# A change to a kernel

A Trainium2 kernel in Tile for eight cores. Each change is traced through the code before it is run; then its result is given, and at the end why.

## The inputs

From the reference program:

~~~python
kernel_name = 'mk_decoder_postln_d1_seqx_r4_79042a'
~~~

The reference program's inputs, by name, type and shape, before any split over the cores:

~~~text
x: bfloat16 [2, 512, 1024]
ctx_4096: bfloat16 [2, 1024, 1024]
L0_attn_attn_qkvw: bfloat16 [1024, 3072]
L0_attn_attn_qkvb: bfloat16 [3072]
L0_attn_attn_ow: bfloat16 [1024, 1024]
L0_attn_attn_ob: bfloat16 [1024]
L0_xattn_x1_scale: bfloat16 [1]
L0_xattn_x1_zp: bfloat16 [1]
L0_xattn_x2_scale: bfloat16 [1]
L0_xattn_x2_zp: bfloat16 [1]
L0_ffn_W_base: bfloat16 [1024, 1024]
L0_ffn_b_base: bfloat16 [1024]
L0_ffn_W_router: bfloat16 [8, 1024]
L0_ffn_A: bfloat16 [8, 16, 1024]
L0_ffn_B: bfloat16 [8, 1024, 16]
~~~

## The kernel

This version passes the check below. Parts that the changes do not touch are left out, as marked.

~~~python
import random
import concourse.bass as bass
from concourse import mybir
from concourse.libnrt import PhysicalAddress, get_dma_mask_from_physical, logical_to_physical_core_id
from concourse.masks import make_identity
from concourse.kernels.custom_comms.mesh import (
    tile_mesh_allgather_device,
    tile_mesh_alltoall_device,
)
ALL = ("core_a", "core_b", "hbm")
GROUPS = [list(range(8))]
def input_shard_spec():
    return {
        "x": ("core_a", None, None),
        "ctx_4096": ("core_a", None, None),
        "L0_ffn_W_base": (ALL, None),
        "L0_ffn_A": (None, None, ALL),
        "L0_ffn_B": (None, ALL, None),
    }
dt = mybir.dt
A = mybir.AluOpType
F = mybir.ActivationFunctionType
AX = mybir.AxisListType
E = mybir.EngineType
BF, F32 = dt.bfloat16, dt.float32
HD = 32
SM = 1.0 / 32.0**0.5
NORM2_MAX = 420.0
class Plan:
    def __init__(self, free, switch=0.1):
        self.free = free
        self.switch = switch
        self.ops = []
    def add(self, eng, cost, fn, *deps, lag=None, tail=0.0, at=0.0, mode="full"):
        ends = mode if isinstance(mode, tuple) else (mode, mode)
        self.ops.append(dict(eng=eng, cost=cost, fn=fn, deps=deps, lag=lag, tail=tail, at=at, out=[], mode=ends))
        n = len(self.ops) - 1
        for d in deps:
            self.ops[d]["out"].append(n)
        return n
    def lag(self, a, b):
        if a["lag"] is not None:
            return a["lag"]
        if a["eng"] == "pe":
            return 0.0 if b["eng"] == "pe" else 0.2
        return 0.14
    def prepare(self):
        ops = self.ops
        for o in reversed(ops):
            o["path"] = o["cost"] + max([self.lag(o, ops[n]) + ops[n]["path"] for n in o["out"]] + [o["tail"]])
            o["wait"] = [(d, self.lag(ops[d], o)) for d in o["deps"]]
    def place(self, noise):
        ops = self.ops
        busy = {e: [] for e in self.free}
        starts = [0.0] * len(ops)
        ends = [0.0] * len(ops)
        prio = [0.0] * len(ops)
        for n in reversed(range(len(ops))):
            prio[n] = max([ops[n]["path"] + noise[n]] + [prio[k] + 1e-6 for k in ops[n]["out"]])
        for n in sorted(range(len(ops)), key=lambda n: -prio[n]):
            o = ops[n]
            start = max(o["at"], self.free[o["eng"]])
            for d, lag in o["wait"]:
                start = max(start, ends[d] + lag)
            cost, slots = o["cost"], busy[o["eng"]]
            where = len(slots)
            for i, (a, b) in enumerate(slots):
                if start + cost <= a:
                    where = i
                    break
                if b > start:
                    start = b
            starts[n], ends[n] = start, start + cost
            slots.insert(where, (start, ends[n]))
        return starts
    def timed(self, starts):
        ops = self.ops
        order = sorted(range(len(ops)), key=lambda n: (starts[n], -ops[n]["cost"], n))
        free = dict(self.free)
        real = [0.0] * len(ops)
        ends = [0.0] * len(ops)
        mode = "full"
        last = 0.0
        for n in order:
            o = ops[n]
            start = max(o["at"], free[o["eng"]])
            for d, lag in o["wait"]:
                start = max(start, ends[d] + lag)
            end = start + o["cost"]
            if o["eng"] == "pe":
                if o["mode"][0] != mode:
                    end += self.switch
                mode = o["mode"][1]
            real[n], ends[n] = start, end
            free[o["eng"]] = end
            last = max(last, end + o["tail"])
        return last, sum(real) / len(real), order, real, ends
    def improve(self, seed, tries):
        ops, rng = self.ops, random.Random(seed)
        noise = [0.0] * len(ops)
        best = self.timed(self.place(noise))
        for _ in range(tries):
            scale = rng.choice((0.1, 0.4, 1.0))
            share = rng.choice((0.03, 0.1, 0.3))
            new = [x + rng.uniform(-scale, scale) if rng.random() < share else x for x in noise]
            got = self.timed(self.place(new))
            if got[:2] <= best[:2]:
                best, noise = got, new
        for _ in range(3 * tries):
            scale = rng.choice((0.2, 0.6, 1.5))
            share = rng.choice((0.01, 0.03, 0.1))
            starts = [x + rng.uniform(-scale, scale) if rng.random() < share else x for x in best[3]]
            for n, o in enumerate(ops):
                for d in o["deps"]:
                    if starts[n] <= starts[d]:
                        starts[n] = starts[d] + 1e-6
            got = self.timed(starts)
            if got[:2] <= best[:2]:
                best = got
        return best
    def run(self, filler=None, tries=0, seeds=1):
        self.prepare()
        best = min((self.improve(seed, tries) for seed in range(seeds)), key=lambda got: got[:2])
        last = self.free["pe"]
        for n in best[2]:
            o = self.ops[n]
            if o["eng"] == "pe":
                if filler:
                    filler(best[3][n] - last)
                last = best[4][n]
            o["fn"]()
def kernel(tc, ins, outs):
    nc = tc.nc
    out = outs[0]
    x = ins["x"][0]
    with (
        tc.sbuf_pool(name="c", bufs=1) as cp,
        tc.sbuf_pool(name="st", bufs=2) as sp,
        tc.sbuf_pool(name="s1", bufs=1) as s1,
        tc.psum_pool(name="misc", bufs=1) as pm,
    ):
        pool_s = tc.psum_pool(name="big", bufs=3)
        pb = pool_s.__enter__()
        pc = [None]
        pid = nc.partition_id()
        own = pid % 4
        bat4 = (pid // 4) * 4
        def T(shape, dtype, name):
            return cp.tile(shape, dtype, name=name)
        nc.scalar.preload_act_table_set("natural_log_exp_and_others")
        wz = T([128, 512], BF, "wz")
        nc.vector.memset(wz[:], 0.0)
        w = T([128, 8, 3, 256], BF, "w")
        qw = ins["L0_attn_attn_qkvw"].rearrange("(k p) (t c) -> p k t c", p=128, t=3)
        xT = T([128, 8, 512], BF, "xT")
        def load_w(eng, t, h):
            k4 = slice(h * 4, h * 4 + 4)
            eng.dma_start(out=w[:, k4, t, :], in_=qw[:, k4, t, bass.ds(own * 256, 256)])
        def load_xT(c, n=2, eng=nc.sync):
            eng.dma_start_transpose(out=xT[:, c : c + n, :], in_=x[:, c * 128 : (c + n) * 128])
        for h in range(2):
            for t in range(2):
                load_w(nc.scalar, t, h)
        qb = T([4, 128], BF, "qb")
        qbr = ins["L0_attn_attn_qkvb"].rearrange("(t g p) -> t g p", t=3, g=8)
        for t in range(2):
            nc.scalar.dma_start(out=qb[2 * t : 2 * t + 2, :], in_=qbr[t, bass.ds(own * 2, 2), :])
        sc = T([128, 4], BF, "sc")
        load_xT(0, 3)
        load_xT(3, 3)
        load_xT(6, 1)
        load_xT(7, 1)
        nc.sync.dma_start(out=w[:, :, 2, :], in_=qw[:, :, 2, bass.ds(own * 256, 256)])
        vb = T([128, 256], BF, "vb")
        nc.sync.dma_start(
            out=vb[:],
            in_=ins["L0_attn_attn_qkvb"]
            .rearrange("(o t c) -> o t c", o=1, t=3)[:, 2, bass.ds(own * 256, 256)]
            .to_broadcast([128, 256]),
        )
        for i, n in enumerate(("x1_scale", "x1_zp", "x2_scale", "x2_zp")):
            nc.sync.dma_start(
                out=sc[:, i : i + 1],
                in_=ins["L0_xattn_" + n].rearrange("(o c) -> o c", o=1).to_broadcast([128, 1]),
            )
        GW = [T([128, 8, 256], BF, f"GW{i}") for i in range(4)]
        GAB = T([128, 8, 256], BF, "GAB")
        gs = T([128, 1280], BF, "gs")
        nc.sync.dma_start_transpose(
            out=gs[:, 0:1024].rearrange("p (k o) -> p k o", k=8), in_=ins["L0_ffn_W_base"][:, :]
        )
        ident = T([128, 128], BF, "ident")
        make_identity(nc, ident[:])
        ow = T([128, 8, 1024], BF, "ow")
        owr = ins["L0_attn_attn_ow"].rearrange("(k p) n -> p k n", p=128)
        ctx = T([128, 8, 1024], BF, "ctx")
        cr = ins["ctx_4096"][0].rearrange("(k p) n -> p k n", p=128)
        b8 = T([128, 2, 128], BF, "b8")
        nc.gpsimd.memset(b8[:], 0.0)
        am = T([128, 128], BF, "am")
        bm = T([128, 8, 16], BF, "bm")
        wr = T([8, 1024], BF, "wr")
        for k in range(0, 8, 2):
            nc.sync.dma_start(out=ctx[:, k : k + 2], in_=cr[:, k : k + 2])
        nc.sync.dma_start(out=am[:], in_=ins["L0_ffn_A"].rearrange("e r d -> (e r) d"))
        nc.sync.dma_start(out=wr[:], in_=ins["L0_ffn_W_router"][:, :])
        nc.sync.dma_start(out=bm[:], in_=ins["L0_ffn_B"].rearrange("e o r -> o e r"))
        nc.sync.dma_start(out=b8[0:8, 0, :], in_=ins["L0_attn_attn_ob"].rearrange("(j c) -> j c", j=8))
        nc.sync.dma_start(out=b8[0:8, 1, :], in_=ins["L0_ffn_b_base"].rearrange("(j c) -> j c", j=8))
        for k in range(0, 8, 2):
            nc.sync.dma_start(out=ow[:, k : k + 2], in_=owr[:, k : k + 2])
        mean = T([128, 128], BF, "mean")
        nc.vector.memset(mean[:], 1.0 / 1024.0)
        sel = T([128, 8, 64], BF, "sel")
        hsel = T([128, 4], BF, "hsel")
        nc.vector.memset(hsel[:], 0.0)
        for h in range(4):
            nc.vector.memset(hsel[h * 32 : h * 32 + 32, h : h + 1], 1.0)
        onef = T([128, 1], F32, "onef")
        nc.vector.memset(onef[:], 1.0)
        va = T([128, 4, 8, 33], BF, "va")
        nc.vector.memset(va[:, :, :, 32:33], 1.0)
        ya = [
            ctx[:, 4 * u : 4 * u + 4].rearrange("p k n -> p (k n)").rearrange("p (r f) -> p r f", r=8) for u in range(2)
        ]
        qbf = T([128, 2, 2], F32, "qbf")
        scf = T([128, 4], F32, "scf")
        inv = T([128, 4], F32, "inv")
        ss = T([128, 6], F32, "ss")
        nc.vector.memset(ss[:, 5:6], 1e-5)
        def scale_constants():
            nc.vector.tensor_copy(out=scf[:], in_=sc[:])
            nc.vector.reciprocal(out=inv[:], in_=scf[:])
            nc.vector.tensor_tensor(out=ss[:, 0:1], in0=inv[:, 0:1], in1=inv[:, 2:3], op=A.mult)
            nc.vector.tensor_scalar(
                out=ss[:, 1:2], in0=ss[:, 0:1], scalar1=ss[:, 0:1], scalar2=1e-5, op0=A.mult, op1=A.mult
            )
            nc.vector.tensor_scalar(out=ss[:, 2:3], in0=scf[:, 1:2], scalar1=-1.0, scalar2=None, op0=A.mult)
            nc.vector.tensor_scalar(out=ss[:, 3:4], in0=scf[:, 3:4], scalar1=-1.0, scalar2=None, op0=A.mult)
        qT = T([128, 2, 512], BF, "qT")
        kT = T([128, 2, 512], BF, "kT")
        qk = (qT, kT)
        def proj_qk(g):
            if g:
                ps = [pm.tile([128, 512], F32, name=n)[:] for n in ("m0", "m1")]
            else:
                ps = [pb.tile([128, 512], F32, name="S")[:] for _ in range(2)]
            def evacuate_q():
                for u in range(2):
                    nc.vector.tensor_scalar(
                        out=qT[:, g, u * 256 : u * 256 + 256].rearrange("p (i t) -> p i t", i=4),
                        in0=ps[0].rearrange("p (i u t) -> p u i t", u=2, i=4)[:, u],
                        scalar1=qbf[:, 0, g : g + 1],
                        scalar2=None,
                        op0=A.add,
                    )
            order = [(kt, t) for kt in range(8) for t in range(2)]
            if g:
                order.sort(key=lambda n: n[1])
            for kt, t in order:
                nc.tensor.matmul(
                    ps[t],
                    lhsT=w[:, kt, t, g * 128 : g * 128 + 128],
                    rhs=xT[:, kt, :],
                    start=kt == 0,
                    stop=kt == 7,
                )
                if g and kt == 7 and t == 0:
                    evacuate_q()
                yield
            if not g:
                evacuate_q()
            for h in range(2):
                c = slice(h * 256, h * 256 + 256)
                if g == 0:
                    nc.scalar.activation(
                        out=kT[:, g, c], in_=ps[1][:, c], func=F.Identity, bias=qbf[:, 1, g : g + 1]
                    )
                else:
                    nc.vector.tensor_scalar(
                        out=kT[:, g, c], in0=ps[1][:, c], scalar1=qbf[:, 1, g : g + 1], scalar2=None, op0=A.add
                    )
        def proj_v(jp):
            ps = pm.tile([128, 2, 256], F32, name=("m0", "m1")[jp])
            for jj in range(2):
                j = jp * 2 + jj
                for kt in range(8):
                    nc.tensor.matmul(
                        ps[:, jj, :],
                        lhsT=xT[:, kt, j * 128 : j * 128 + 128],
                        rhs=w[:, kt, 2, :],
                        start=kt == 0,
                        stop=kt == 7,
                    )
                    if kt % 2:
                        yield
            nc.vector.tensor_tensor(
                out=va[:, jp * 2 : jp * 2 + 2, :, 0:32],
                in0=ps[:].rearrange("p j (h d) -> p j h d", h=8),
                in1=vb[:].rearrange("p (h d) -> p h d", h=8).unsqueeze(1).to_broadcast([128, 2, 8, 32]),
                op=A.add,
            )
        pT = [T([128, 8, 4, 256], BF, f"pT{u}") for u in range(2)]
        cn = [T([128, 2, 2, 4, 32], BF, f"cn{u}") for u in range(2)]
        def queries(g, u):
            return qT[:, g, u * 256 : u * 256 + 256]
        def scores(u, g):
            for jp in range(2):
                S = [pb.tile([128, 2, 2, 256], F32, name="S") for _ in range(2)]
                for jj in range(2):
                    for h in range(4):
                        j = jp * 2 + jj
                        r = slice(h * 32, h * 32 + 32)
                        nc.tensor.matmul(
                            S[h // 2][:, h % 2, jj, :],
                            lhsT=kT[r, g, j * 128 : j * 128 + 128],
                            rhs=queries(g, u)[r],
                            start=True,
                            stop=True,
                        )
                for hp in range(2):
                    h0 = g * 4 + hp * 2
                    nc.scalar.activation(
                        out=pT[u][:, h0 : h0 + 2, jp * 2 : jp * 2 + 2, :], in_=S[hp][:], func=F.Exp, scale=SM
                    )
                yield
        def pv(u, g):
            pt = pm.tile([128, 2, 4, 33], F32, name=("m0", "m1")[g])
            n = 0
            for jp in range(2):
                for hp in range(2):
                    for hh in range(2):
                        for jj in range(2):
                            for qc in range(2):
                                h = hp * 2 + hh
                                j = jp * 2 + jj
                                nc.tensor.matmul(
                                    pt[:, qc, h, :],
                                    lhsT=pT[u][:, g * 4 + h, j, qc * 128 : qc * 128 + 128],
                                    rhs=va[:, j, g * 4 + h, :],
                                    start=n == 0,
                                    stop=j == 3,
                                    skip_group_check=True,
                                )
                                n += 1
                    if hp:
                        yield
            rd = sp.tile([128, 2, 4, 1], F32, name="rd")
            nc.vector.reciprocal(out=rd[:], in_=pt[:, :, :, 32:33])
            nc.vector.tensor_tensor(
                out=cn[u][:, g], in0=pt[:, :, :, 0:32], in1=rd[:].to_broadcast([128, 2, 4, 32]), op=A.mult
            )
        def safe_attention(u):
            for g in range(2):
                for h in range(4):
                    for qc in range(2):
                        r = slice(h * 32, h * 32 + 32)
                        S = pc[0].tile([128, 512], F32, name="c10")
                        nc.tensor.matmul(
                            S[:], lhsT=queries(g, u)[r, qc * 128 : qc * 128 + 128], rhs=kT[r, g, :], start=True, stop=True
                        )
                        mx = sp.tile([128, 1], F32, name="fmx")
                        nc.vector.reduce_max(out=mx[:], in_=S[:], axis=AX.X)
                        nc.vector.tensor_scalar(out=mx[:], in0=mx[:], scalar1=-SM, scalar2=None, op0=A.mult)
                        p = sp.tile([128, 4, 128], BF, name="fp")
# ... lines 366 to 368 left out
                        tp = pc[0].tile([128, 4, 128], BF, name="c00")
                        for j in range(4):
                            nc.tensor.transpose(tp[:, j, :], p[:, j, :], ident[:])
                        fT = sp.tile([128, 4, 128], BF, name="fT")
                        nc.vector.tensor_copy(out=fT[:], in_=tp[:])
                        pt = pc[0].tile([128, 33], F32, name="s0")
                        for j in range(4):
                            nc.tensor.matmul(
                                pt[:], lhsT=fT[:, j, :], rhs=va[:, j, g * 4 + h, :], start=j == 0, stop=j == 3
                            )
                        rd = sp.tile([128, 1], F32, name="frd")
# ... lines 380 to 388 left out
        def pack_transpose(u):
            tp = pm.tile([128, 2, 2, 128], BF, name=("m1", "m0")[u])
            for g in range(2):
                for qc in range(2):
                    nc.tensor.transpose(tp[:, g, qc, :], cn[u][:, g, qc].rearrange("p h d -> p (h d)"), ident[:])
            return tp
        def pack_copy(u, tp):
            nc.vector.tensor_copy(
                out=cc_src[u][:, bass.ds(bat4, 4), 0:128].rearrange("p s (g t) -> p s g t", g=2),
                in_=tp[:].rearrange("p g c (i t) -> p (c i) g t", i=2),
            )
        def pack(u):
            pack_copy(u, pack_transpose(u))
        def exchange_send(u, cc=None):
            if cc is None:
                tile_mesh_alltoall_device(tc, cc_dst[u][:], cc_src[u][:], replica_groups=GROUPS, stream="safe")
            else:
                n = cc.remote_dma_broadcast_einops(
                    cc_dst[u][:], cc_src[u][:], remote_sem=cc.sems[u], rearrange="R P S F -> S P R F"
                )
                cc.wait_inc(cc.sems[u], n, acquire=[cc_dst[u][:]])
        def exchange_recv(u, eng):
            eng.tensor_copy(
                out=cT[u][:].rearrange("p (s g) t -> p s g t", g=2),
                in_=cc_dst[u][:, bass.ds(bat4, 4), 0:128].rearrange("p s (g t) -> p s g t", g=2),
            )
        def gather(cc, sem, dst, src):
            n = cc.remote_dma_broadcast_einops(dst, src, remote_sem=cc.sems[sem], repeat="R p f -> S p R f")
            cc.wait_inc(cc.sems[sem], n, acquire=[dst])
# ... lines 418 to 423 left out
                def phys(r):
                    return PhysicalAddress.from_phys(logical_to_physical_core_id(base + r, node), node_id=node)
# ... lines 426 to 448 left out
        def bank_pair(u, shape=(128, 4, 64)):
            return [pc[0].tile(list(shape), F32, name=f"c{u}{h}") for h in range(2)]
        def small(u):
            return pc[0].tile([128, 512], F32, name=f"s{u}")
        def add_means(mp, x):
            for k in range(8):
                nc.tensor.matmul(
                    mp,
                    lhsT=q2m[:, k : k + 1].to_broadcast([128, 128]),
                    rhs=x[:, k, :],
                    start=k == 0,
                    stop=k == 7,
                    skip_group_check=True,
                )
        def chain(P, u, src, q2_ready=(), m_ready=(), w_ready=(), ab_ready=(), b_ready=()):
            D = {}
            us = slice(u * 64, u * 64 + 64)
            mm = nc.tensor.matmul
            act, dve, pe = "act", "dve", "pe"
            def open_o():
                D["po"] = bank_pair(u)
            def resid_o(h):
                po = D["po"]
                for jj in range(4):
                    mm(
                        po[h][:, jj, :],
                        lhsT=ident[:],
                        rhs=xo[:, h * 4 + jj, us],
                        start=jj == 0,
                        stop=False,
                        skip_group_check=True,
                    )
                mm(po[h][:], lhsT=b8[:, 0, :], rhs=sel[:, H4[h], :], start=False, stop=False, skip_group_check=True)
            def weights(ps, wt, x, h, kts, last):
                for kt in kts:
                    for jj in range(4):
                        j = h * 4 + jj
                        mm(
                            ps[h][:, jj, :],
                            lhsT=wt[:, kt, j * 128 : j * 128 + 128],
                            rhs=x[:, kt, :],
                            start=last is None and kt == 0 and jj == 0,
                            stop=kt == last,
                            skip_group_check=True,
                        )
            rs = []
            for h in range(2):
                def f(h=h):
                    if h == 0:
                        open_o()
                    resid_o(h)
                rs.append(P.add(pe, 0.27, f, *rs))
            xp = s1.tile([128, 2, 8, 64], BF, name=f"xp{u}")
# ... lines 502 to 520 left out
            def stats():
                D["st"] = small(u)[:, 0:128].rearrange("p (a t) -> p a t", a=2)
                for kt in range(8):
                    mm(D["st"], lhsT=mean[:], rhs=xp[:, :, kt, :], start=kt == 0, stop=kt == 7)
            st = P.add(pe, 0.53, stats, *mom, prev, lag=0.2)
            m = s1.tile([128, 64], F32, name=f"m{u}")
            v = s1.tile([128, 64], F32, name=f"vr{u}")
            r = s1.tile([128, 64], F32, name=f"r{u}")
            t = s1.tile([128, 8, 64], F32, name=f"t{u}")
            y1 = s1.tile([128, 8, 64], F32, name=f"v{u}")
            q1u = s1.tile([128, 8, 64], dt.uint8, name=f"q1u{u}")
            q1 = s1.tile([128, 8, 64], BF, name=f"q1{u}")
            x1 = s1.tile([128, 8, 64], BF, name=f"x1{u}")
            x2 = s1.tile([128, 8, 64], BF, name=f"x2{u}")
            x2b = s1.tile([128, 8, 64], BF, name=f"x2b{u}")
            rb = r[:].unsqueeze(1).to_broadcast([128, 4, 64])
            mb = m[:].unsqueeze(1).to_broadcast([128, 4, 64])
            ms = P.add(act, 0.1, lambda: nc.scalar.activation(out=v[:], in_=D["st"][:, 0, :], func=F.Square), st)
            mc = P.add(act, 0.1, lambda: nc.scalar.copy(out=m[:], in_=D["st"][:, 0, :]), st)
# ... lines 540 to 581 left out
            def means():
                D["sm"] = small(u)
                add_means(D["sm"][:, 0:64], q1)
            def x_part(h, k):
                if h == 0 and k == 0:
                    D["px"] = bank_pair(u)
                weights(D["px"], q2, q1, h, range(k * 4, k * 4 + 4), None)
            def x_resid(h):
                for jj in range(4):
                    mm(
                        D["px"][h][:, jj, :],
                        lhsT=ident[:],
                        rhs=x1[:, h * 4 + jj, :],
                        start=False,
                        stop=True,
                        skip_group_check=True,
                    )
# ... lines 599 to 604 left out
            mz = s1.tile([128, 64], F32, name=f"mb{u}")
            xq = s1.tile([128, 8, 64], BF, name=f"xq{u}")
            mb2 = mz[:].unsqueeze(1).to_broadcast([128, 4, 64])
            mc = P.add(act, 0.1, lambda: nc.scalar.copy(out=mz[:], in_=D["sm"][:, 0:64]), me)
            var = ()
# ... lines 610 to 623 left out
                def vsum(h=h):
                    for kt in range(4 * h, 4 * h + 4):
                        mm(D["sm"][:, 64:128], lhsT=mean[:], rhs=xq[:, kt, :], start=kt == 0, stop=kt == 7)
# ... lines 627 to 643 left out
            def piece(j):
                return D["pf"][j // 2 % 2][j // 4 * 64 : j // 4 * 64 + 64, j % 2 * 128 : j % 2 * 128 + 128]
            def logits():
                D["lp"] = pm.tile([64, 8], F32, name="m1")
                for kt in range(8):
                    mm(D["lp"][:], lhsT=x2[:, kt, :], rhs=wrT[:, kt, :], start=kt == 0, stop=kt == 7)
            def lora_in():
                D["s3"] = small(u)
                for kt in range(8):
                    mm(D["s3"][:, 192:256], lhsT=GAB[:, kt, 0:128], rhs=x2[:, kt, :], start=kt == 0, stop=kt == 7)
            def resid(c):
                for j in (0, 4, 1, 5, 2, 6, 3, 7):
                    if j // 2 % 2 == c:
                        mm(piece(j), lhsT=x2b[:, j, :], rhs=ident[:], start=False, stop=False, skip_group_check=True)
            def ffn(c, kts):
                if c == 0 and kts[0] == 0:
# ... lines 660 to 671 left out
            def lora_out(c):
                for h in range(2):
                    mm(
                        D["pf"][c][h * 64 : h * 64 + 64, :],
                        lhsT=hw[:],
                        rhs=GAB[:, 4 * h + 2 * c : 4 * h + 2 * c + 2, 128:256],
                        start=False,
                        stop=True,
                        skip_group_check=True,
                    )
            xb = P.add(
                "pool",
                1.1,
                lambda: nc.gpsimd.tensor_tensor(
                    out=x2b[:], in0=x2[:], in1=bT[:].unsqueeze(2).to_broadcast([128, 8, 64]), op=A.add
                ),
                *x2s,
# ... lines 689 to 705 left out
            phs = s1.tile([128, 64], F32, name=f"phs{u}")
            m8 = s1.tile([64, 8], F32, name=f"m8{u}")
            nm = s1.tile([64, 1], F32, name=f"nm{u}")
            ex_ = s1.tile([64, 8], F32, name=f"ex{u}")
            cm = s1.tile([64, 8], F32, name=f"cm{u}")
            sm = s1.tile([64, 1], F32, name=f"sm{u}")
            rs_ = s1.tile([64, 1], F32, name=f"rs{u}")
            cmx = s1.tile([128, 8, 16], BF, name=f"cmx{u}")
            nc.gpsimd.memset(cmx[64:128], 0.0)
            hw = s1.tile([128, 64], BF, name=f"hw{u}")
# ... lines 716 to 735 left out
            n = P.add(
                dve,
                0.2,
                lambda: nc.vector.tensor_scalar(
                    out=cmx[0:64],
                    in0=cm[:].unsqueeze(2).to_broadcast([64, 8, 16]),
                    scalar1=rs_[:],
                    scalar2=None,
# ... lines 744 to 747 left out
            def expand():
                for h in range(2):
                    hs = slice(64 * h, 64 * h + 64)
                    mm(
                        D["s3"][hs, 256:320],
                        lhsT=cmx[:].rearrange("p e r -> p (e r)")[:, hs],
                        rhs=ident[:, 0:64],
                        start=True,
                        stop=True,
                        skip_group_check=True,
                    )
# ... lines 759 to 767 left out
            bn = s1.tile([128, 2, 6], F32, name=f"bn{u}")
            mv = s1.tile([128, 2], F32, name=f"mv{u}")
            m2 = s1.tile([128, 2], F32, name=f"m2{u}")
            lv = s1.tile([128, 1], F32, name=f"lv{u}")
            r3 = s1.tile([128, 1], F32, name=f"r3{u}")
            zc = s1.tile([128, 256], F32, name=f"zc{u}")
            nb = s1.tile([128, 1], F32, name=f"nb{u}")
            y = s1.tile([128, 512], BF, name=f"y{u}")
# ... lines 776 to 789 left out
            def pair_means():
                for h in range(2):
                    hs = slice(64 * h, 64 * h + 64)
                    mm(
                        D["s3"][hs, 320:322],
                        lhsT=pair[:, hs],
                        rhs=mv[:],
                        start=True,
                        stop=True,
                        skip_group_check=True,
                    )
            n = P.add(pe, 0.15, pair_means, n, lag=0.2, mode="half")
            e2 = P.add(dve, 0.07, lambda: nc.vector.tensor_copy(out=m2[:], in_=D["s3"][:, 320:322]), n)
            n = P.add(
                dve,
                0.13,
                lambda: nc.vector.scalar_tensor_tensor(
                    out=lv[:], in0=m2[:, 0:1], scalar=m2[:, 0:1], in1=m2[:, 1:2], op0=A.mult, op1=A.subtract
                ),
                e2,
            )
            if u:
                n1 = P.add(
                    dve,
                    0.39,
                    lambda: nc.vector.tensor_scalar(
                        out=zc[:], in0=D["pf"][0][:], scalar1=m2[:, 0:1], scalar2=None, op0=A.subtract
                    ),
                    e2,
                )
            n = P.add(
                act, 0.2, lambda: nc.scalar.activation(out=lv[:], in_=lv[:], func=F.Ln, bias=ss[:, 5:6], scale=-1.0), n
            )
            n = P.add(act, 0.1, lambda: nc.scalar.activation(out=r3[:], in_=lv[:], func=F.Exp, scale=-0.5), n)
            if not u:
                n1 = P.add(
                    dve,
                    0.13,
                    lambda: nc.vector.tensor_scalar(
                        out=nb[:], in0=m2[:, 0:1], scalar1=r3[:], scalar2=-1.0, op0=A.mult, op1=A.mult
                    ),
                    n,
                )
            def scaled(c):
                return lambda: nc.vector.tensor_scalar(
                    out=y[:, c * 256 : c * 256 + 256],
                    in0=D["pf"][c][:],
                    scalar1=m2[:, 0:1],
                    scalar2=r3[:],
                    op0=A.subtract,
                    op1=A.mult,
                )
            if u:
                y0 = P.add(
                    dve,
                    0.27,
                    lambda: nc.vector.tensor_scalar(
                        out=y[:, 0:256], in0=zc[:], scalar1=r3[:], scalar2=None, op0=A.mult
                    ),
                    n,
                    n1,
                )
                y1_ = P.add(dve, 0.45, scaled(1), y0, lag=-0.3)
            else:
                y0 = P.add(dve, 0.45, scaled(0), n, e2)
                y1_ = P.add(
                    act,
                    0.45,
                    lambda: nc.scalar.activation(
                        out=y[:, 256:512], in_=D["pf"][1][:], func=F.Identity, scale=r3[:], bias=nb[:]
                    ),
                    n1,
                )
            return y0, y1_
        orr = out.rearrange("b (i u t) f -> u t (b i) f", i=4, u=2)
        def store(u, h, c, r, src, eng=nc.sync):
            o = h.start * 8 + c.start
            eng.dma_start(out=orr[u][:, r, o : o + c.stop - c.start], in_=src)
        def run(gen):
            for _ in gen:
                pass
        sq = T([128, 2, 2, 512], BF, "sq")
        def squares(g, eng=nc.vector):
            for t in range(2):
                eng.tensor_tensor(out=sq[:, t, g], in0=qk[t][:, g], in1=qk[t][:, g], op=A.mult)
        def bound_check():
            n2 = pb.tile([128, 64], F32, name="S")
            for n in range(16):
                t, g, j = n // 8, n // 4 % 2, n % 4
                nc.tensor.matmul(
                    n2[:, n * 4 : n * 4 + 4],
                    lhsT=sq[:, t, g, j * 128 : j * 128 + 128],
                    rhs=hsel[:],
                    start=True,
                    stop=True,
                )
            big = T([128, 64], F32, "bigc")
            cnt = T([128, 1], F32, "cnt")
            nc.vector.tensor_scalar(
                out=big[:], in0=n2[:], scalar1=NORM2_MAX, scalar2=None, op0=A.is_gt, op1=A.add, accum_out=cnt[:]
            )
            nc.vector.tensor_copy(out=cc_src[1][:, :, 128:129], in_=cnt[:].unsqueeze(1).to_broadcast([128, 8, 1]))
        def quantise(k):
            nc.gpsimd.tensor_scalar(
                out=cu[:, k], in0=ctx[:, k], scalar1=inv[:, 2:3], scalar2=scf[:, 3:4], op0=A.mult, op1=A.add
            )
        def unbias(k):
            acc = q2s[:, k : k + 1]
            if k < 5:
                nc.vector.tensor_scalar(
                    out=q2[:, k], in0=cu[:, k], scalar1=ss[:, 3:4], scalar2=None, op0=A.add, op1=A.add, accum_out=acc
                )
            else:
                nc.scalar.activation(out=q2[:, k], in_=cu[:, k], func=F.Identity, bias=ss[:, 3:4], accum_out=acc)
        def share_transpose():
            tp = pm.tile([128, 3, 128], BF, name="m1")
            nc.tensor.transpose(tp[:, 0, :], am[:], ident[:])
            nc.tensor.transpose(tp[:, 2, 64:72], b8[0:8, 1, :], ident[0:8, 0:8])
            nc.tensor.transpose(tp[:, 1, :], bm[:].rearrange("o e r -> o (e r)"), ident[:])
            for k in range(8):
                nc.tensor.transpose(tp[:, 2, k * 8 : k * 8 + 8], wr[:, k * 128 : k * 128 + 128], ident[0:8, 0:8])
            return tp
        def share_copy(tp):
            nc.vector.tensor_copy(out=gs[:, 1024:1152], in_=tp[:, 0, :])
            nc.vector.tensor_scalar(out=gs[:, 1152:1280], in0=tp[:, 1, :], scalar1=2.0, scalar2=None, op0=A.mult)
            nc.vector.tensor_copy(out=bT[:], in_=tp[:, 2, 64:72])
            nc.vector.tensor_copy(out=wrT[:].rearrange("p k e -> p (k e)"), in_=tp[:, 2, 0:64])
        q2 = T([128, 8, 1024], BF, "q2")
        cu = T([128, 8, 1024], dt.uint8, "cu")
        q2s = T([128, 8], F32, "q2s")
        q2m = T([128, 8], dt.float16, "q2m")
        wrT = T([128, 8, 8], BF, "wrT")
        xo = T([128, 8, 128], BF, "xo")
        bT = T([128, 8], BF, "bT")
        with tc.manual_schedule(engines={E.PE, E.Pool, E.DVE, E.Activation}):
            wu = pb.tile([128, 512], F32, name="S")
            for _ in range(8):
                nc.tensor.matmul(wu[:], lhsT=wz[:, 0:128], rhs=wz[:], start=True, stop=True)
            def drain(gen, n):
                for _ in range(n):
                    next(gen, None)
            first = proj_qk(0)
            drain(first, 14)
            tp = pm.tile([128, 2, 2], BF, name="m1")
            nc.tensor.transpose(tp[:].rearrange("p t g -> p (t g)"), qb[:], ident[0:4, 0:4])
            nc.vector.tensor_copy(out=qbf[:], in_=tp[:])
            run(first)
            c1 = tc.collective(
                replica_groups=GROUPS,
                shared_outs=[cc_dst[0][:], cc_dst[1][:], GAB[:], *(g[:] for g in GW)],
                sems=7,
            )
            cc = c1.__enter__()
            def warm(n):
                t = pm.tile([128, 512], F32, name="m0")
                for _ in range(n):
                    nc.tensor.matmul(t[:], lhsT=ident[:], rhs=wz[:], start=True, stop=True)
            quads = [scores(0, 0), scores(1, 0), scores(0, 1), scores(1, 1)]
            qk1, v0, v1 = proj_qk(1), proj_v(0), proj_v(1)
            drain(qk1, 3)
            next(quads[0])
            nc.vector.tensor_copy(out=sel[:], in_=ident[:, 0:8].unsqueeze(2).to_broadcast([128, 8, 64]))
            nc.vector.tensor_copy(out=xo[:], in_=xT[:, :, bass.ds(own * 128, 128)])
            pair = T([128, 128], F32, "pair")
            for i in range(2):
                for k in range(2):
                    nc.vector.tensor_scalar(
                        out=pair[i * 64 : i * 64 + 64, k * 64 : k * 64 + 64],
                        in0=ident[i * 64 : i * 64 + 64, i * 64 : i * 64 + 64],
                        scalar1=0.5,
                        scalar2=None,
                        op0=A.mult,
                    )
            scale_constants()
            squares(0)
            for k in range(5):
                quantise(k)
            drain(qk1, 5)
            next(quads[0])
            drain(qk1, 5)
            next(quads[1])
            drain(qk1, 4)
            drain(v0, 2)
            unbias(0)
            next(quads[1])
            drain(v0, 5)
            unbias(1)
            next(quads[2])
            drain(v0, 2)
            unbias(2)
            drain(v1, 4)
            next(quads[2])
            drain(v1, 5)
            squares(1, nc.gpsimd)
            for k in (5, 6, 7):
                quantise(k)
            p00, p01 = pv(0, 0), pv(0, 1)
            next(p00)
            next(quads[3])
            run(p00)
            run(p01)
            next(quads[3])
            p10, p11 = pv(1, 0), pv(1, 1)
            drain(p10, 1)
            pack(0)
            exchange_send(0, cc)
            run(p10)
            bound_check()
            run(p11)
            nc.scalar.activation(out=ss[:, 4:5], in_=inv[:, 0:1], func=F.Ln)
            pool_s.__exit__(None, None, None)
            pool_c = tc.psum_pool(name="chain", bufs=1, reuse_waits="tile")
            pc[0] = pool_c.__enter__()
            P = Plan({"pe": 26.94, "act": 26.64, "dve": 27.7, "pool": 27.5})
            box = {}
            u3 = P.add("dve", 1.2, lambda: unbias(3))
            un = [u3, P.add("dve", 1.2, lambda: unbias(4))]
            un += [P.add("act", 1.14, lambda k=k: unbias(k)) for k in (5, 6, 7)]
            rm = P.add(
                "dve",
                0.07,
                lambda: nc.vector.tensor_scalar(out=q2m[:], in0=q2s[:], scalar1=1.0 / 1024.0, scalar2=None, op0=A.mult),
                *un,
            )
            rv = P.add("dve", 0.2, lambda: exchange_recv(0, nc.vector), tail=30)
            def pack_a():
                box["tp"] = pack_transpose(1)
            pk = P.add("pe", 0.27, pack_a, at=27.87, tail=30)
            pk = P.add("dve", 0.33, lambda: pack_copy(1, box["tp"]), pk, tail=30)
            sw = P.add("pool", 1.4, lambda: exchange_send(1, cc), pk, tail=28)
            sw = P.add("dve", 0.2, lambda: exchange_recv(1, nc.vector), sw, tail=26)
            sh = P.add("pe", 0.55, lambda: box.update(sh=share_transpose()), sw)
            sh = P.add("dve", 0.43, lambda: share_copy(box["sh"]), sh)
            gw = []
            for i in range(4):
                gw.append(
                    P.add(
                        "pool",
                        0.1,
                        lambda i=i: gather(cc, 3 + i, GW[i][:], gs[:, 256 * i : 256 * i + 256]),
                        sw,
                        lag=3.0 + 1.36 * i,
                        tail=20 - i,
                    )
                )
            gab = P.add("pool", 0.1, lambda: gather(cc, 2, GAB[:], gs[:, 1024:1280]), sh, *gw[-1:], lag=3.0, tail=16)
            def next_block():
                c1.__exit__(None, None, None)
                box["c2"] = tc.collective(replica_groups=GROUPS, shared_outs=ya, sems=8)
                box["cc"] = box["c2"].__enter__()
            nb_ = P.add("pool", 0.5, next_block, gab)
            def count():
                nc.vector.reduce_sum(out=fsum[:], in_=cc_dst[1][:, :, 128], axis=AX.X)
            def total():
                box["tot"] = pm.tile([1, 1], F32, name="m1")
                nc.tensor.matmul(box["tot"][:], lhsT=fsum[:], rhs=onef[:], start=True, stop=True)
            fsum = T([128, 1], F32, "fsum")
            flag = T([1, 1], dt.int32, "flag")
            fl = P.add("dve", 0.1, count, sw, sh)
            fl = P.add("pe", 0.1, total, fl)
            fl = P.add("dve", 0.1, lambda: nc.vector.tensor_copy(out=flag[:], in_=box["tot"][:]), fl)
            out_a = chain(P, 0, (rv,), un, (rm,), gw, (gab,), (sh,))
            out_b = chain(P, 1, (sw,), un, (rm,), gw, (gab,), (sh,))
            def send(u):
                send_first(box["cc"], u)
            sa = P.add("pool", 1.0, lambda: send(0), *out_a, nb_, tail=10.6)
            P.add("pool", 1.0, lambda: send(1), *out_b, sa, tail=7)
            P.run(lambda gap: warm(int((gap - 0.2) / 0.263)) if gap > 0.5 else None, tries=2500, seeds=12)
            box["c2"].__exit__(None, None, None)
            bad = nc.values_load(flag[:], min_val=0, max_val=1 << 20)
        with tc.If(bad > 0):
            for u in range(2):
                safe_attention(u)
                pack(u)
                exchange_send(u)
                exchange_recv(u, nc.vector)
                P = Plan({"pe": 0, "act": 0, "dve": 0, "pool": 0})
                chain(P, u, ())
                P.run()
                tile_mesh_allgather_device(
                    tc, ya[u], ys[u], "R p f -> S p R f", replica_groups=GROUPS, stream="safe"
                )
                for h in range(2):
                    hs = slice(64 * h, 64 * h + 64)
                    store(u, hs, slice(0, 512), slice(0, 8), ya[u][hs])
        pool_c.__exit__(None, None, None)
~~~

## The check

Each version is built for the chip and then run in the instruction-level simulator with its race detector on. The run must end, and the outputs must be finite and agree with the reference within bounds. A version can fail by a data race, a semaphore race, a deadlock, NaN or inf, wrong values, a read of memory that it has not written, or a refusal by the build. The simulator fills memory that was never written with NaN and refuses most reads of bytes that still belong to an earlier tile. Tile gives a tile its slot at its first write; tiles of one tag take their slots in the order in which the code first writes them, while other ready work may be reordered; a deadlock over slots is found when the kernel is built.

## Change 1, to the kernel above

~~~diff
--- before.py
+++ after.py
@@ -156,39 +156,33 @@
         def load_w(eng, t, h):
             k4 = slice(h * 4, h * 4 + 4)
             eng.dma_start(out=w[:, k4, t, :], in_=qw[:, k4, t, bass.ds(own * 256, 256)])
-        def load_xT(c, n=2, eng=nc.sync):
-            eng.dma_start_transpose(out=xT[:, c : c + n, :], in_=x[:, c * 128 : (c + n) * 128])
+        def load_xT(c, n):
+            nc.sync.dma_start_transpose(out=xT[:, c : c + n, :], in_=x[:, c * 128 : (c + n) * 128])
         for h in range(2):
             for t in range(2):
                 load_w(nc.scalar, t, h)
-        qb = T([4, 128], BF, "qb")
-        qbr = ins["L0_attn_attn_qkvb"].rearrange("(t g p) -> t g p", t=3, g=8)
-        for t in range(2):
-            nc.scalar.dma_start(out=qb[2 * t : 2 * t + 2, :], in_=qbr[t, bass.ds(own * 2, 2), :])
+        qb = T([2, 2, 128], BF, "qb")
+        qkvb = ins["L0_attn_attn_qkvb"]
+        nc.scalar.dma_start(
+            out=qb[:], in_=qkvb.rearrange("(t g p) -> g t p", t=3, g=8)[bass.ds(own * 2, 2), 0:2, :]
+        )
+        for c, n in ((0, 3), (3, 3), (6, 1), (7, 1)):
+            load_xT(c, n)
         sc = T([128, 4], BF, "sc")
-        load_xT(0, 3)
-        load_xT(3, 3)
-        load_xT(6, 1)
-        load_xT(7, 1)
+        for i, n in enumerate(("x1_scale", "x1_zp", "x2_scale", "x2_zp")):
+            nc.sync.dma_start(
+                out=sc[:, i : i + 1],
+                in_=ins["L0_xattn_" + n].rearrange("(o c) -> o c", o=1).to_broadcast([128, 1]),
+            )
         nc.sync.dma_start(out=w[:, :, 2, :], in_=qw[:, :, 2, bass.ds(own * 256, 256)])
         vb = T([128, 256], BF, "vb")
         nc.sync.dma_start(
             out=vb[:],
-            in_=ins["L0_attn_attn_qkvb"]
-            .rearrange("(o t c) -> o t c", o=1, t=3)[:, 2, bass.ds(own * 256, 256)]
-            .to_broadcast([128, 256]),
+            in_=qkvb.rearrange("(o t c) -> o t c", o=1, t=3)[:, 2, bass.ds(own * 256, 256)].to_broadcast([128, 256]),
         )
-        for i, n in enumerate(("x1_scale", "x1_zp", "x2_scale", "x2_zp")):
-            nc.sync.dma_start(
-                out=sc[:, i : i + 1],
-                in_=ins["L0_xattn_" + n].rearrange("(o c) -> o c", o=1).to_broadcast([128, 1]),
-            )
         GW = [T([128, 8, 256], BF, f"GW{i}") for i in range(4)]
         GAB = T([128, 8, 256], BF, "GAB")
         gs = T([128, 1280], BF, "gs")
-        nc.sync.dma_start_transpose(
-            out=gs[:, 0:1024].rearrange("p (k o) -> p k o", k=8), in_=ins["L0_ffn_W_base"][:, :]
-        )
         ident = T([128, 128], BF, "ident")
         make_identity(nc, ident[:])
         ow = T([128, 8, 1024], BF, "ow")
@@ -202,6 +196,9 @@
         wr = T([8, 1024], BF, "wr")
         for k in range(0, 8, 2):
             nc.sync.dma_start(out=ctx[:, k : k + 2], in_=cr[:, k : k + 2])
+        nc.sync.dma_start_transpose(
+            out=gs[:, 0:1024].rearrange("p (k o) -> p k o", k=8), in_=ins["L0_ffn_W_base"][:, :]
+        )
         nc.sync.dma_start(out=am[:], in_=ins["L0_ffn_A"].rearrange("e r d -> (e r) d"))
         nc.sync.dma_start(out=wr[:], in_=ins["L0_ffn_W_router"][:, :])
         nc.sync.dma_start(out=bm[:], in_=ins["L0_ffn_B"].rearrange("e o r -> o e r"))
@@ -931,7 +928,8 @@
             first = proj_qk(0)
             drain(first, 14)
             tp = pm.tile([128, 2, 2], BF, name="m1")
-            nc.tensor.transpose(tp[:].rearrange("p t g -> p (t g)"), qb[:], ident[0:4, 0:4])
+            for t in range(2):
+                nc.tensor.transpose(tp[:, t, :], qb[:, t, :], ident[0:2, 0:2])
             nc.vector.tensor_copy(out=qbf[:], in_=tp[:])
             run(first)
             c1 = tc.collective(
~~~

### Trace

1. The hunks in diff order.
- `load_xT` loses its defaults and its `eng` argument; it still writes `xT` from the sync queue.
- `qb` goes from `[4, 128]` to `[2, 2, 128]`. Two scalar-queue DMAs through `qbr` become one through `qkvb` viewed as `g t p`.
- The four `load_xT` calls become a loop.
- The `sc` loads move ahead of the `w[:, :, 2, :]` and `vb` loads, all on sync.
- `vb` reads through the name `qkvb`.
- The transposing DMA into `gs[:, 0:1024]` moves from before `make_identity` to after the four `ctx` loads.
- One transpose of `qb` into `tp` (PSUM tag `m1`) becomes two, for t = 0 and 1.

2. The new bias load. `L0_attn_attn_qkvb` with t=3, g=8, p=128 has 3072 elements at address t·1024 + g·128 + p. The view `"(t g p) -> g t p"` has steps 128, 1024, 1. The slice `[bass.ds(own * 2, 2), 0:2, :]` has shape [2, 2, 128], the shape of `qb[:]`. For own = 0 it reads g = 0, 1; for own = 1, g = 2, 3; for own = 3, g = 6, 7, the last legal pair. So `qb[g, t, p]` holds element t·1024 + (2·own+g)·128 + p. In SBUF, dim 0 is g on partitions 0 and 1, and t and p are steps inside the partition row of 256 elements. Does the destination step partitions in a later dim, which the Trainium skill's DMA page warns is mis-addressed? No: t steps 128 elements along the row, and only dim 0 steps partitions. The innermost run is contiguous on both sides. No dtype conversion or accumulation appears, so the scalar queue may issue it. The slowest dims are both 2, so two engines carry it, with few descriptors.

3. The transposes. The old source had row 2t+g, so one transpose gave `tp[p, 2t+g]`, which is `tp[p, t, g]`. The new loop runs twice. At t = 0, `qb[:, 0, :]` is [2, 128], the identity `ident[0:2, 0:2]` is [2, 2], and the output `tp[:, 0, :]` is [128, 2]. At t = 1, `qb[:, 1, :]` goes to `tp[:, 1, :]`. Result: `tp[p, t, g] = qb[g, t, p]`, the same bias value as before. Is the order of g and t swapped at the consumer? `proj_qk` reads `qbf[:, 0, g : g + 1]` for queries and `qbf[:, 1, g : g + 1]` for keys, and `qbf` is `[128, 2, 2]` copied from `tp[:]`. The axes agree.

4. Does the second transpose damage the first? The PSUM page of the Trainium skill says a transpose of 2-byte elements writes in pairs as one 4-byte word, so odd counts or starts would spoil neighbours. Here each output is two bf16 elements, 4 bytes, at row offsets 0 and 4. The first fills word 0 and the second word 1; neither is odd or misaligned. The same page says each such transpose clears the bank's written-bits but not its data, and it never accumulates. So word 0 survives the t = 1 transpose. All eight bytes of each of the 128 partitions are written before `nc.vector.tensor_copy(out=qbf[:], in_=tp[:])` reads them.

5. Could the bit clear hurt an open accumulation? At this moment `first` has advanced 14 steps of 16, so its two groups are open: kt = 0..6 are done and kt = 7 is still to come. Those groups live in `ps = [pb.tile([128, 512], F32, name="S")[:] for _ in range(2)]`, each 2 KiB, a full bank. `tp` is tag `m1` of pool `pm`, a separate bank. The last two matmuls therefore still add to intact bits.

6. Operands of the added PE instruction: both operands start at partition 0 in SBUF and are bf16, and the output starts at partition 0. `ident` is completed by `make_identity`, and its upper 2×2 corner is the 2×2 identity, so the contraction over two partitions gives exact values. The DVE reader waits on both PE writers; the tile's access history covers `tp`, and nothing in the hunk bypasses that tracking. The next use of `m1` is `proj_qk(1)`, whose slot is released after the `qbf` copy, as a reader of `tp`. No cycle: the copy needs only the two transposes, which need the one `qb` DMA.

7. Names. `qbr` is gone; the printed lines use it only in the removed loop. `load_xT` is called only by the new loop, with both arguments: (0,3), (3,3), (6,1), (7,1), covering chunks 0–2, 3–5, 6 and 7, all eight. `qkvb` is defined before the `vb` load. Inside `for c, n in` the variables leak into `kernel`, but the printed later uses of `c` and `n` rebind them.

8. The moved `sc` loads. All four still write columns 0..3 from sources of their own. The reader is `scale_constants()`, called later under the manual schedule with a tracked wait on the tile. Tags in `cp` are one per name with `bufs=1`, so first-write order does not permute slots.

9. The moved `gs` transpose. Bytes written: columns 0..1023. First read: `gather(cc, 3 + i, GW[i][:], gs[:, 256 * i : 256 * i + 256])`, traced much later. `share_copy` writes columns 1024..1279, disjoint. Do the `ctx` loads ahead of it wait on anything that the transpose must precede? They write a fresh `bufs=1` tile with no earlier reader, so sync never stalls there on PE, Pool or the collective. `ya` aliases `ctx` only in the second collective.

10. Two crossbar hazards remain. Concurrent transposing streams would corrupt each other, but all printed transposing DMAs here are on sync, a single stream. Now that `gs` runs later, can it meet remote writes, which the DMA page calls a hang risk? It is traced before `c1.__enter__()` and `exchange_send(0, cc)`, and Tile serializes transposes against remote-DMA sends. The transpose itself depends on no remote event, so a send held behind it is delayed, never blocked.

11. Space. `qb` grows from 256 to 512 bytes per partition, as the allocator counts the free size. The full total cannot be formed because several allocations sit in left-out lines; the growth is 256 bytes. PSUM use is unchanged: the same `tp` shape and tag.

12. The parts partly left out, `ffn`, `safe_attention` and `send_first` among them, do not feed the changed lines as printed, so nothing is inferred from them. No fault was found. The riskiest new access is the second transpose into the same `m1` tile as the first; `tp[:, t, :]`, an aligned 4-byte pair per t, closes it, and the `g t p` view matches `qb[:, t, :]`. Forecast: the version should pass with the same values.

Verdict before the run: it passes the check (chance of passing: 95 in 100).

### Result

The version passed the check.

## Why change 1 passed

A near version read memory that it had not written, or went out of bounds:

~~~text
concourse.bass_interp.WorkerFailure: Worker process crashed during simulation: 1 (exit code 1), 2 (exit code 1), 3 (exit code 1), 4 (exit code 1), 5 (exit code 1), 6 (exit code 1), 7 (exit code 1), 8 (exit code 1)
Worker 1 raised ValueError: qb_125: access pattern [[256, 2], [1, 256]] at element offset 0, with 2-byte elements, spans bytes [0, 512) of each partition, counted from the tensor's first byte there, but the tensor's bytes there are [0, 256). On trn2 a run past the end does not wrap into the next partition: it lands on whatever is allocated after the tensor in the same one. Keep the access inside the tensor, or allocate one tensor that covers the whole range
[cut]
~~~

From that version to this one:

~~~diff
--- before.py
+++ after.py
@@ -162,9 +162,8 @@
             for t in range(2):
                 load_w(nc.scalar, t, h)
-        qb = T([4, 128], BF, "qb")
+        qb = T([2, 2, 128], BF, "qb")
         qkvb = ins["L0_attn_attn_qkvb"]
         nc.scalar.dma_start(
-            out=qb[:].rearrange("(t g) p -> t g p", t=2),
-            in_=qkvb.rearrange("(t g p) -> t g p", t=3, g=8)[0:2, bass.ds(own * 2, 2), :],
+            out=qb[:], in_=qkvb.rearrange("(t g p) -> g t p", t=3, g=8)[bass.ds(own * 2, 2), 0:2, :]
         )
         for c, n in ((0, 3), (3, 3), (6, 1), (7, 1)):
@@ -930,5 +929,6 @@
             drain(first, 14)
             tp = pm.tile([128, 2, 2], BF, name="m1")
-            nc.tensor.transpose(tp[:].rearrange("p t g -> p (t g)"), qb[:], ident[0:4, 0:4])
+            for t in range(2):
+                nc.tensor.transpose(tp[:, t, :], qb[:, t, :], ident[0:2, 0:2])
             nc.vector.tensor_copy(out=qbf[:], in_=tp[:])
             run(first)
~~~

The place most likely to break is the single DMA that fills `qb`. The Trainium skill's SBUF and DMA pages state the rule that decides it: an SBUF operand takes its partitions from dim 0 alone, and later dims step along the partition's row.

The near version kept `qb` as `[4, 128]`, a 256-byte bf16 row, and wrote `qb[:].rearrange("(t g) p -> t g p", t=2)`. There t steps 256 elements, g 128 and p 1. Because g steps one whole row, g and p join into a run of 256. The message prints exactly this, `[[256, 2], [1, 256]]`, spanning bytes `[0, 512)` against `[0, 256)`.

In the passing version `qb = T([2, 2, 128], BF, "qb")` has a 512-byte row. Dim 0 is g, stepping one row, while t and p stay inside it. The source view `g t p` matches that order.

The reader had to change too. `nc.tensor.transpose(tp[:, t, :], qb[:, t, :], ident[0:2, 0:2])` runs for each t and rebuilds `tp[p, t, g]`, the order that `qbf[:, 0, g : g + 1]` and `qbf[:, 1, g : g + 1]` expect. Each output is two bf16 elements, one aligned word, so the second transpose spares the first. Neither version was run on a chip.

The trace in hindsight. The forecast was right. Step 2 decided it: it asked whether the destination steps partitions in a later dim and closed that with t stepping 128 elements inside a 256-element row. The near version's message confirms that this was the live risk. Steps 3 and 4 closed the axis order and the word pairing. One remark in step 9 is too narrow: `ya` is a view of `ctx` from its definition on, and the `tc.If(bad > 0)` arm also gathers into `ya[u]` and stores from it, so it is not used in the second collective alone. Both uses come long after the `ctx` loads, so that step's conclusion stands. The recounts hold: 3072 bias elements, 14 of 16 matmuls issued before the transposes, 256 bytes of growth for `qb`. The pass settles the doubt about space in step 11, and it shows that the later `gs` transpose brought no race, deadlock or wrong value in the simulator. Step 12 rests nothing on the left-out lines. The crossbar hazards of step 10 were not tried on a chip, so there the step rests on its argument alone.

To carry over. When several small DMAs are merged into one with a multi-dimensional SBUF view, check that only dim 0 steps partitions, and that the later dims fit in the tile's row; then recheck the axis order at each reader of the reshaped tile.
